# A change to a kernel

A Trainium2 kernel in raw Bass. Each change is traced through the code before it is run; then its result is given, and at the end why.

## The inputs

From the reference program:

~~~python
kernel_name = 'mk_macaron_d4_jaxref_r8_2a4abe'
~~~

The reference program's inputs, by name, type and shape:

~~~text
L0_attn_w: float32 [16, 256, 128]
L0_attn_Wq: float32 [128, 128]
L0_attn_Wk: float32 [128, 128]
L0_attn_Wv: float32 [128, 128]
L0_attn_Wr: float32 [128, 128]
L0_attn_u_bias: float32 [16, 8]
L0_attn_v_bias: float32 [16, 8]
L0_ffn_bn_gamma: float32 [128]
L0_ffn_bn_beta: float32 [128]
L0_ffn_w_q: float32 [2048, 128]
L0_ffn_keys_p: float32 [8, 32, 2, 128]
L0_ffn_down: float32 [8192, 128]
L0_ffn_up: float32 [8192, 128]
L1_attn_W_qkv: float32 [384, 128]
L1_attn_W_o: float32 [128, 128]
L1_ffn_wqkv: float32 [2, 128, 1536]
L1_ffn_q_scale: float32 [2, 64]
L1_ffn_k_scale: float32 [2, 64]
L1_ffn_wo: float32 [2, 512, 128]
L1_ffn_ln_g: float32 [2, 128]
L1_ffn_ln_b: float32 [2, 128]
L1_ffn_w1: float32 [2, 128, 682]
L1_ffn_b1: float32 [2, 682]
L1_ffn_w2: float32 [2, 341, 128]
L1_ffn_b2: float32 [2, 128]
L2_attn_W_q: float32 [128, 128]
L2_attn_W_k: float32 [128, 128]
L2_attn_W_v: float32 [128, 128]
L2_attn_b_q: float32 [128]
L2_attn_b_k: float32 [128]
L2_attn_b_v: float32 [128]
L2_ffn_router_w: float32 [128, 64]
L2_ffn_gate_w: float32 [64, 128, 64]
L2_ffn_up_w: float32 [64, 128, 64]
L2_ffn_down_w: float32 [64, 64, 128]
L2_ffn_shared_gate_w: float32 [128, 64]
L2_ffn_shared_up_w: float32 [128, 64]
L2_ffn_shared_down_w: float32 [64, 128]
L3_attn_latent_queries: float32 [1, 64, 16, 8]
L3_attn_W_k: float32 [128, 128]
L3_attn_W_v: float32 [128, 128]
L3_attn_W_g: float32 [1024, 128]
L3_attn_W_p: float32 [128, 128]
L3_ffn_w_gate: int32 [384, 128]
L3_ffn_w_up: int32 [384, 128]
L3_ffn_w_down: int32 [128, 384]
~~~

## The kernel

This version passes the check below. Parts that the changes do not touch are left out, as marked.

~~~python
from contextlib import ExitStack
import numpy as np
import concourse.bass as bass
from concourse import mybir
F32 = mybir.dt.float32
I32 = mybir.dt.int32
U32 = mybir.dt.uint32
ALU = mybir.AluOpType
ACT = mybir.ActivationFunctionType
AX = mybir.AxisListType.X
ds = bass.ds
P = 128
D = 128
NB = 16
L = 256
# ... lines 16 to 55 left out
    turn = np.zeros((D, 2, L))
# ... lines 57 to 79 left out
    half = np.arange(0, 64, 2, dtype=f)
    inv = (1.0 / 10000.0 ** (half / f(64))).astype(f).astype(np.float64)
    base = ((half + 0.4 * 64) / (1.4 * 64)).astype(np.float64)
# ... lines 83 to 105 left out
    return eng.dma_start(dst, src, allow_slow_non_contiguous=True).then_inc(sem, 16)
# ... lines 107 to 110 left out
        turned = ph.ps("turned", [P, NBLK, BLK])
        loaded = [ph.sem(f"loaded{q}") for q in range(4)]
        turned_up = ph.sem("turned_up")
        rows = x.rearrange("b (u p) c -> p (b u) c", p=P)
# ... lines 115 to 139 left out
        rows = ph.sb("rows", [P, NT, D])
        turned = ph.ps("turned", [P, NBLK, BLK])
# ... lines 142 to 175 left out
        at = [slice(s * BLK, (s + 1) * BLK) for s in range(NBLK)]
# ... lines 177 to 180 left out
        src = hs if learned else X
# ... lines 182 to 242 left out
    scale = D ** -0.5
# ... lines 244 to 247 left out
        S, E = ph.sb("S", [P, 2, L]), ph.sb("E", [P, 2, L])
        ET = ph.sb("ET", [P, 2, 2, P])
        least, total, share = (ph.sb(n, [P, 2]) for n in ("least", "total", "share"))
# ... lines 251 to 254 left out
        SC, TU = ph.ps("SC", [P, 2, 512]), ph.ps("TU", [P, 2, 512])
# ... lines 256 to 258 left out
        sm = {n: ph.sem(n) for n in names}
# ... lines 260 to 320 left out
                    dve.tensor_copy(xs[:, :], XN[:, seq]).then_inc(sm["staged"], 1)
# ... lines 322 to 349 left out
def head_attention(nc, tag, kind, R, XN, A, W, ident):
    nh, width, strip, ostrip, scale = HEADS[kind], WIDTH[kind], STRIP, OUT_STRIP[kind], SCALE[kind]
# ... lines 352 to 356 left out
    keys = (lambda t: L) if kind == "rel" else (lambda t: P * (t + 1))
# ... lines 358 to 361 left out
    with Phase(nc, tag) as ph:
# ... lines 363 to 365 left out
        S, E = ph.sb("S", [P, RS, L]), ph.sb("E", [P, RE, L])
        ET = ph.sb("ET", [P, RT, 2, P])
        least, total, share = (ph.sb(n, [P, 2 * NU]) for n in ("least", "total", "share"))
        oT = ph.sb("oT", [P, GO, L])
        PJ = ph.ps("PJ", [P, 2, 512])
        SC = ph.ps("SC", [P, NSC, 512])
        TU = ph.ps("TU", [P, NTU, 512])
        OT = ph.ps("OT", [P, 2, 512])
        wq, wk, wv = (ph.sb(n, [P, VW]) for n in ("wq", "wk", "wv"))
        wo = ph.sb("wo", [P, GO, D])
# ... lines 376 to 380 left out
            qk, rest1, rest2 = (ph.sb(n, [P, 2, L]) for n in ("qk", "rest1", "rest2"))
            part = ph.sb("part", [P, 3, 2, L], BF)
# ... lines 383 to 385 left out
        if kind == "rel":
            qv = ph.sb("qv", [P, 2, L])
            TP = ph.ps("TP", [P, 512])
            ub, vb = ph.sb("ub", [P, 1]), ph.sb("vb", [P, 1])
            wr = ph.sb("wr", [P, nh, 2, P])
            turn = ph.sb("turn", [P, 2, L])
# ... lines 392 to 409 left out
        sm = {n: ph.sem(n) for n in names}
# ... lines 411 to 429 left out
        with nc.Block() as block:
# ... lines 431 to 490 left out
                def stage(q):
                    if not isinstance(q, int) or q > 0:
                        pool.wait_ge(sm["v_made"], q)
                        pool.sem_inc(sm["passed"], 1)
                    pool.tensor_copy(xs[:, :], XN[:, ds(q * L, L)]).then_inc(sm["staged"], 1)
# ... lines 496 to 501 left out
                def split(q):
                    n = 5 * q
                    pool.wait_ge(sm["qk_ready"], q + 1)
                    if not isinstance(q, int) or q > 0:
                        pool.wait_ge(sm["spread_made"], G * q)
                    pool.sem_inc(sm["passed"], 1)
                    pool.tensor_copy(part[:, 0, :, :], qk[:, :, :]).then_inc(sm["split"], 1)
                    pool.wait_ge(sm["split"], n + 1)
                    pool.tensor_tensor(rest1[:, :, :], qk[:, :, :], part[:, 0, :, :], ALU.subtract).then_inc(sm["split"], 1)
                    pool.wait_ge(sm["split"], n + 2)
                    pool.sem_inc(sm["passed"], 1)
                    pool.tensor_copy(part[:, 1, :, :], rest1[:, :, :]).then_inc(sm["split"], 1)
                    pool.wait_ge(sm["split"], n + 3)
                    pool.tensor_tensor(rest2[:, :, :], rest1[:, :, :], part[:, 1, :, :], ALU.subtract).then_inc(sm["split"], 1)
                    pool.wait_ge(sm["split"], n + 4)
                    pool.sem_inc(sm["passed"], 1)
                    pool.tensor_copy(part[:, 2, :, :], rest2[:, :, :]).then_inc(sm["split"], 1)
# ... lines 519 to 523 left out
                        pool.tensor_tensor(qk[:, :, :], parts[:, 0, :, :], parts[:, 1, :, :], ALU.add).then_inc(sm["qk_ready"], 1)
# ... lines 525 to 547 left out
                def body(g, j):
                    if kind == "rel":
                        rel_step(g, j)
                    prepare(*ahead(g, j))
# ... lines 552 to 698 left out
                def body(g, j):
                    if kind == "rel" and j % 2 == 0:
                        make_a(j // 2 + 1, 2 * nh * g)
                    score(g, j)
                    if j >= turn_lag:
                        turn_up(g, j - turn_lag)
                    if j >= value_lag:
                        value(g, j - value_lag)
                    prepare(*ahead(g, j))
                    if j >= NU:
                        epilogue(*behind(g, j))
# ... lines 710 to 719 left out
            def _(act):
# ... lines 721 to 752 left out
                def raise_up(g, j):
# ... lines 754 to 758 left out
                    act.activation(E[:, j % RE, 0:nk], S[:, j % RS, 0:nk], ACT.Exp, bias=least[:, at:at + 1],
                                   scale=-1.0, accum_out=total[:, at:at + 1]).then_inc(sm["exped"], 1)
                def share_out(g, j):
                    n, nk, at = units(g, j), keys(j % 2), j % (2 * NU)
                    act.wait_ge(sm["summed"], n + 1)
                    act.activation(E[:, j % RE, 0:nk], E[:, j % RE, 0:nk], ACT.Copy,
                                   scale=share[:, at:at + 1]).then_inc(sm["shared"], 1)
# ... lines 766 to 772 left out
                def body(g, j):
                    prepare(*ahead(g, j))
                    if j % NU == NU // 2 + value_lag:
                        copy_output(2 * g + j // NU, 0)
                    if j >= NU and j % NU == value_lag:
                        copy_output(2 * g + j // NU - 1, 1)
                    if j >= exp_lag:
                        raise_up(g, j - exp_lag)
                    if kind == "win":
                        if j >= share_lag:
                            share_out(g, j - share_lag)
                    elif j >= turn_lag:
                        copy_turned(g, j - turn_lag)
                steps(act, prepare, body)
            @block.vector
            def _(dve):
                dve.sem_inc(sm["added"], 1)
# ... lines 790 to 794 left out
                def stage(q):
                    dve.tensor_copy(xs[0:64, :], XN[0:64, ds(q * L, L)])
                    dve.tensor_copy(xs[64:P, 1:L], XN[64:P, ds(q * L, L - 1)]).then_inc(sm["staged"], 1)
                def split(q, n):
                    if n == 0:
                        dve.wait_ge(sm["qk_ready"], q + 1)
                        if not isinstance(q, int) or q > 0:
                            dve.wait_ge(sm["spread_made"], G * q)
                    else:
                        dve.wait_ge(sm["split"], 5 * q + n)
                    whole, rest = (qk, rest1, rest2)[n // 2], (rest1, rest2, None)[n // 2]
                    if n % 2 == 0:
                        dve.tensor_copy(part[:, n // 2, :, :], whole[:, :, :]).then_inc(sm["split"], 1)
                    else:
                        dve.tensor_tensor(rest[:, :, :], whole[:, :, :], part[:, n // 2, :, :], ALU.subtract).then_inc(sm["split"], 1)
                def prepare(q, parity, s):
                    later = not isinstance(q, int) or q > 0
                    if small and s == 14:
                        dve.wait_ge(sm["projected"], q + 1)
                        if kind == "rel":
                            src = PJ[:, 0, :]
                            dve.tensor_scalar(qv[:, parity, :], src[:, 0:L], vb[:, 0:1], None, ALU.add)
                            dve.tensor_scalar(qk[:, 0, :], src[:, 0:L], ub[:, 0:1], None, ALU.add)
                            dve.tensor_copy(qk[:, 1, :], src[:, L:2 * L]).then_inc(sm["qk_ready"], 1)
# ... lines 819 to 851 left out
                        dve.tensor_tensor(R[:, ds(e * L, L)], PJ[:, 0, 0:L], R[:, ds(e * L, L)], ALU.add).then_inc(sm["added"], 1)
# ... lines 853 to 858 left out
                def shift(g, j):
                    n, t = units(g, j), j % 2
                    nk = keys(t)
                    if kind == "rel":
                        dve.wait_ge(sm["bd_ready"], n + 1)
                        add = bd[:, t, :]
                    else:
                        dve.wait_ge(sm["scored"], n + 1)
                        add = mask[:, t, 0:nk]
                    if j >= RS:
                        dve.wait_ge(sm["exped"], n - RS + 1)
                    dve.sem_inc(sm["passed"], 1)
# ... lines 871 to 873 left out
                def copy_turned(g, j):
                    n, nk = units(g, j), keys(j % 2)
                    dve.wait_ge(sm["turned"], n + 1)
                    if j >= RT:
                        dve.wait_ge(sm["valued"], n - RT + 1)
                    dve.tensor_copy(ET[:, j % RT, 0:nk // P, :],
                                    TU[:, j % NTU, 0:nk].rearrange("p (c q) -> p c q", q=P)).then_inc(sm["turned_copied"], 1)
                def share_out(g, j):
                    n, nk, at = units(g, j), keys(j % 2), j % (2 * NU)
                    dve.wait_ge(sm["exped"], n + 1)
                    dve.reciprocal(share[:, at:at + 1], total[:, at:at + 1]).then_inc(sm["summed"], 1)
# ... lines 885 to 887 left out
                    dve.tensor_scalar(E[:, j % RE, 0:nk], E[:, j % RE, 0:nk], share[:, at:at + 1], None,
                                      ALU.mult).then_inc(sm["shared"], 1)
                def mask_products(g, j):
                    n, t = units(g, j), j % 2
                    dve.wait_ge(sm["scored"], n + 1)
# ... lines 893 to 897 left out
                def body(g, j):
                    prepare(*ahead(g, j))
                    if j >= NU:
                        epilogue(*behind(g, j))
                    if j >= shift_lag:
                        shift(g, j - shift_lag)
                    if kind == "rel":
                        mask_products(g, j)
                    if j >= share_lag:
                        share_out(g, j - share_lag)
                    if kind == "win" and j >= turn_lag:
                        copy_turned(g, j - turn_lag)
                    if kind == "rel" and j % 2 == 0:
                        make_parts(j // 2 + 1, 2 * nh * g)
                if kind == "win":
                    dve.wait_ge(sm["cleared"], 1)
                    stage(0)
# ... lines 915 to 918 left out
                for j in range(START):
                    body(0, j)
                with dve.Fori(0, NB // 2) as g:
                    for j in range(START, 2 * NU + START):
                        body(g, j)
def window_attention(nc, tag, R, A, W, ident):
    NH, HD, VW = 8, 64, 512
    BF = mybir.dt.bfloat16
    with Phase(nc, tag) as ph:
        xs = ph.sb("xs", [P, 2, L])
        wq, wk, wv = (ph.sb(n, [P, VW]) for n in ("wq", "wk", "wv"))
        wo = ph.sb("wo", [P, 4, D])
        tab = ph.sb("tab", [P, 2, 2, 2, HD])
        qs = ph.sb("qs", [P, 2, 2, HD])
# ... lines 933 to 936 left out
        sq, m1, m2 = (ph.sb(n, [P, 2, NH, HD]) for n in ("sq", "m1", "m2"))
        ssum, clipped, log, inv, near, fine = (ph.sb(n, [P, 2, 2 * NH]) for n in ("ssum", "clipped", "log", "inv", "near", "fine"))
        qk = ph.sb("qk", [P, 2, 2, NH, HD])
        QKT = ph.sb("QKT", [P, 2, 4, L])
        E0, E1 = ph.sb("E0", [P, NH, P]), ph.sb("E1", [P, NH, L])
        nmax = ph.sb("nmax", [P, 16])
        ETa, ETb = ph.sb("ETa", [P, 4, P]), ph.sb("ETb", [P, 4, P])
        V = ph.sb("V", [P, 2, 2, NH, HD + 1])
        rec = ph.sb("rec", [P, 16])
        O = ph.sb("O", [P, 2, 4, 2, HD])
# ... lines 947 to 962 stand in the diff
                load(sp, wq[:, :], W["q"], sm["loaded"])
                load(sp, wk[:, :], W["k"], sm["loaded"])
                load(sp, wv[:, :], W["v"], sm["loaded"])
                load(sp, wo[:, :, :], W["o"], sm["loaded"])
                load(sp, tab[:, :, :, :, :], A["xpos_rows"], sm["loaded"])
                load(sp, qs[:, :, :, :], W["qk_scale_rows"], sm["loaded"])
                load(sp, band[:, :, :], A["band"], sm["loaded"])
            @block.gpsimd
            def _(pool):
                pool.memset(xs[:, :, :], 0.0).then_inc(sm["cleared"], 1)
                pool.memset(E1[:, :, :], 0.0).then_inc(sm["cleared"], 1)
                pool.memset(V[:, :, :, :, :], 1.0).then_inc(sm["cleared"], 1)
                pool.memset(back[:, :], 10.0 * float(np.log(2.0))).then_inc(sm["back_set"], 1)
                pool.tensor_copy(identb[:, :], ident[:, :]).then_inc(sm["tables"], 1)
                pool.wait_ge(sm["loaded"], loads)
                pool.wait_ge(sm["cleared"], 3)
                for g in range(4):
                    pool.tensor_copy(mask0[:, g, :], band[:, 0, 0:P]).then_inc(sm["tables"], 1)
                for g in range(2):
                    pool.tensor_copy(mask1[:, g, :], band[:, 1, 64:L]).then_inc(sm["tables"], 1)
# ... lines 983 to 1161 stand in the diff
                    act.wait_ge(sm["maxed"], 3 * n + u + 1)
                    heads, w = (4, P) if u == 0 else (2, 192)
                    at = (0, 8, 12)[u]
                    for b in range(2):
                        for g in range(heads):
                            hh = b * heads + g
# ... lines 1168 to 1218 stand in the diff
                        return tab[:, t, d, :, lo:hi].rearrange("p w (o c) -> p w o c", o=1).broadcast_to([P, 2, NH, hi - lo])
                    dve.tensor_tensor(m1[:, :, :, :], src, table(0, 0, HD), ALU.mult)
# ... lines 1221 to 1230 stand in the diff
                    dve.wait_ge(sm["inverted"], 2 * n + t + 1)
                    dve.tensor_tensor(near[:, t, :], inv[:, t, :], inv[:, t, :], ALU.mult).then_inc(sm["doubled"], 1)
# ... lines 1233 to 1239 stand in the diff
                    dve.wait_ge(sm["scored"], 3 * n + u + 1)
                    heads, w = (4, P) if u == 0 else (2, 192)
                    at = (0, 8, 12)[u]
                    src = S[:, :, 0:heads * w].rearrange("p b (g k) -> p b g k", g=heads)
                    dst = nmax[:, at:at + 2 * heads].rearrange("p (b g) -> p b g", b=2)
                    dve.tensor_reduce(dst, src, AX, ALU.max, negate=True).then_inc(sm["maxed"], 1)
# ... lines 1246 to 1301 stand in the diff
    NC = 3
    width = [min(P, HID - c * P) for c in range(NC)]
    U = 2
    with Phase(nc, tag) as ph:
        wg, wu = ph.sb("wg", [P, HID]), ph.sb("wu", [P, HID])
        wd = ph.sb("wd", [P, NC, D])
        gate_on, hid = ph.sb("gate_on", [P, 2, BLK]), ph.sb("hid", [P, U, NC, BLK])
        G, UP = ph.ps("G", [P, 2, BLK]), ph.ps("UP", [P, 2, BLK])
        OUT = ph.ps("OUT", [P, U, BLK])
        names = "loaded weights_ready gate_made up_made gated hidden out_made trip_done".split()
        sm = {n: ph.sem(n) for n in names}
# ... lines 1313 to 1318 left out
        with nc.Block() as block:
            @block.sync
            def _(sp):
                if gelu:
# ... lines 1323 to 1326 left out
                    for dst, o in ((ba, 0), (bg, HID)):
                        load(sp, dst[:, 0:2], W["b1"][o:o + 2 * P].rearrange("(c p) -> p c", p=P), sm["loaded"])
                        load(sp, dst[0:width[2], 2:3], W["b1"][o + 2 * P:o + HID].rearrange("(p c) -> p c", c=1), sm["loaded"])
# ... lines 1330 to 1335 left out
            def _(pe):
# ... lines 1337 to 1339 left out
                with pe.Fori(0, NBLK // U) as g:
                    pe.wait_ge(sm["trip_done"], g + 1)
                    def down(s):
                        pe.wait_ge(sm["hidden"], NC * (U * g + s) + NC)
                        for c in range(NC):
                            last = pe.matmul(OUT[:, s, :], wd[0:width[c], c, :], hid[0:width[c], s, c, :],
                                             start=c == 0, stop=c == NC - 1)
                        last.then_inc(sm["out_made"], 1)
                    for k in range(U * NC):
                        s, c = k // NC, k % NC
                        x = XN[:, ds((U * g + s) * BLK, BLK)]
# ... lines 1351 to 1375 left out
            def _(dve):
                dve.sem_inc(sm["trip_done"], 1)
                dve.wait_ge(sm["loaded"], loads)
                if not gelu:
                    for dst, src in ((wg, ig), (wu, iu)):
                        dve.tensor_scalar(dst[:, :], src[:, :], 1.0 / 127.0, None, ALU.mult).then_inc(sm["weights_ready"], 1)
                    dve.tensor_scalar(wd[:, :, :], idn[:, :, :], 1.0 / 127.0, None, ALU.mult).then_inc(sm["weights_ready"], 1)
                with dve.Fori(0, NBLK // U) as g:
                    def residual(s):
                        dve.wait_ge(sm["out_made"], U * g + s + 1)
                        at = ds((U * g + s) * BLK, BLK)
                        if gelu:
                            o = dve.scalar_tensor_tensor(R[:, at], OUT[:, s, :], b2[:, 0:1], R[:, at], ALU.add, ALU.add)
                        else:
                            o = dve.scalar_tensor_tensor(R[:, at], OUT[:, s, :], 0.5, R[:, at], ALU.mult, ALU.add)
                        if s == U - 1:
                            o.then_inc(sm["trip_done"], 1)
# ... lines 1393 to 1411 left out
def latent_attention(nc, tag, X, XN, A, W, ident):
    scale = 8 ** -0.5
    NP_ = 8
    with Phase(nc, tag) as ph:
# ... lines 1416 to 1431 left out
        PJ, PV = ph.ps("PJ", [P, 512]), ph.ps("PV", [P, 512])
        SC, GA, TR = ph.ps("SC", [P, 2, 512]), ph.ps("GA", [P, 2, 512]), ph.ps("TR", [P, 2, 512])
# ... lines 1434 to 1436 left out
        sm = {n: ph.sem(n) for n in names}
# ... lines 1438 to 1441 left out
        with nc.Block() as block:
# ... lines 1443 to 1527 left out
            def _(act):
                def copy_values(n):
                    act.wait_ge(sm["v_made"], n + 1)
                    act.activation(V[:, :], PV[:, 0:P], ACT.Copy).then_inc(sm["v_copied"], 1)
# ... lines 1532 to 1534 left out
                def exponentials(n):
                    act.wait_ge(sm["s2_made"], n + 1)
                    act.activation(pr[:, :, :], s2[:, :, :], ACT.Exp).then_inc(sm["s_exped"], 1)
                    act.wait_ge(sm["g1_made"], 4 * n + 4)
                    act.activation(g2[:, 1, :, :], g1[:, 1, :, :], ACT.Exp, scale=scale).then_inc(sm["g_exped"], 1)
# ... lines 1540 to 1559 left out
                dve.sem_inc(sm["added"], 1)
                dve.wait_ge(sm["loaded"], loads)
                def stage(q):
                    if not isinstance(q, int):
                        dve.wait_ge(sm["g_made"], 4 * q)
                    dve.tensor_copy(xs[:, :], XN[:, ds(q * L, L)]).then_inc(sm["staged"], 1)
                    for n in range(2):
                        o = dve.tensor_copy(xopen[:, n, :], XN[:, ds(q * L + n * P, 64)])
                    o.then_inc(sm["staged"], 1)
# ... lines 1569 to 1615 left out
                    dve.tensor_tensor(X[:, at], PJ[:, 0:L], X[:, at], ALU.add).then_inc(sm["added"], 1)
def product_key_experts(nc, tag, X, XN, A, W, ident, eps):
    NH, NK, E = 8, 32, 1024
    U = 2
    NU = U * NH
    RING, W_RING = 8, 4
    with Phase(nc, tag) as ph:
        wq = ph.sb("wq", [P, 16, P])
        keys = ph.sb("keys", [P, 2, NH, NK])
# ... lines 1625 to 1635 left out
        S, sg, w = ph.sb("S", [P, RING, E]), ph.sb("sg", [P, RING, E]), ph.sb("w", [P, W_RING, E])
# ... lines 1637 to 1641 left out
        OUT = ph.ps("OUT", [P, 512])
        names = ("loaded stats moments sds invs scales negs affine fused_made fused_ready normed sim_made sim_copied "
                 "tops cands bests summed sigm weighed w_turned h_made h_on mixed out_made added passed").split()
        sm = {n: ph.sem(n) for n in names}
# ... lines 1646 to 1675 left out
                    pe.wait_ge(sm["normed"], tile + 1)
# ... lines 1677 to 1742 left out
                dve.sem_inc(sm["added"], 1)
# ... lines 1744 to 1793 left out
                    dve.scalar_tensor_tensor(X[:, at], OUT[:, 0:U * P], 0.5, X[:, at], ALU.mult, ALU.add).then_inc(sm["added"], 1)
NE, CAP = 64, 64
NPAIRS = NE // 2
def routed_experts(nc, tag, X, XN, A, W, ident, rows_dram):
    NPAIR = NE // 2
    with ExitStack() as keep:
        place = keep.enter_context(nc.sbuf_tensor(f"{tag}_place", [P, NT, NE], F32))
        vals = keep.enter_context(nc.sbuf_tensor(f"{tag}_vals", [P, NT, NPAIR, 3], F32))
# ... lines 1802 to 1813 left out
        rows = ph.sb("rows", [P, U, P])
# ... lines 1815 to 1818 left out
        before = ph.sb("before", [P, 2, NE])
# ... lines 1820 to 1822 left out
        sm = {n: ph.sem(n) for n in names}
# ... lines 1824 to 1932 left out
        R = 6
        hot = ph.sb("hot", [P, R, GE * CAP], BF)
        part = ph.sb("part", [P, NT, NPAIRS, 9], BF)
# ... lines 1936 to 1940 left out
        sm = {n: ph.sem(n) for n in names}
# ... lines 1942 to 1953 left out
                dve.tensor_copy(p9[:, :, 0:3], v3).then_inc(sm["split"], 1)
                dve.wait_ge(sm["split"], 1)
                dve.tensor_tensor(r1, v3, p9[:, :, 0:3], ALU.subtract).then_inc(sm["split"], 1)
                dve.wait_ge(sm["split"], 2)
                dve.tensor_copy(p9[:, :, 3:6], r1).then_inc(sm["split"], 1)
                dve.wait_ge(sm["split"], 3)
                dve.tensor_tensor(r2, r1, p9[:, :, 3:6], ALU.subtract).then_inc(sm["split"], 1)
                dve.wait_ge(sm["split"], 4)
                dve.tensor_copy(p9[:, :, 6:9], r2).then_inc(sm["split"], 1)
# ... lines 1963 to 2010 left out
        sm = {n: ph.sem(n) for n in names}
# ... lines 2012 to 2093 left out
        R = 4
        hot = ph.sb("hot", [P, R, BLK], BF)
        part = ph.sb("part", [P, 3, NPAIR, P], BF)
# ... lines 2097 to 2102 left out
        sm = {n: ph.sem(n) for n in names}
# ... lines 2104 to 2293 left out
~~~

## The check

Each version is built for the chip and then run in the instruction-level simulator with its race detector on. The run must end, and the outputs must be finite and agree with the reference within bounds. A version can fail by a data race, a semaphore race, a deadlock, NaN or inf, wrong values, a read of memory that it has not written, or a refusal by the build. The simulator fills memory that was never written with NaN and refuses most reads of bytes that still belong to an earlier tile.

## Change 1, to the kernel above

~~~diff
--- before.py
+++ after.py
@@ -947,16 +947,28 @@
         oT = ph.sb("oT", [P, 4, L])
         PJ, S, TU, OV = (ph.ps(n, [P, 2, 512]) for n in ("PJ", "S", "TU", "OV"))
         names = ("loaded cleared tables back_set staged qk_made v_made squared m_made ssummed clipped logged inverted "
-                 "doubled halved refined rotated qk_ready turned_qk v_copied scored maxed exped turned0 turned1 copied0 copied1 valued "
-                 "recips normed final added").split()
+                 "doubled halved refined rotated qk_ready v_copied scored maxed exped turned0 turned1 copied0 "
+                 "copied1 valued recips normed final added").split()
         sm = {n: ph.sem(n) for n in names}
         loads = 16 * 7
+        LAST = NB - 1
         flat = (lambda ap: ap.rearrange("p w (h c) -> p w h c", c=HD))
-        def later(n):
-            return not isinstance(n, int) or n > 0
-        FIRST, USES = 2, 6
+        def first(n):
+            return isinstance(n, int) and n == 0
+        def last_one(n):
+            return isinstance(n, int) and n == LAST
         def use(n, k):
-            return FIRST + USES * n + k
+            if first(n) and k == 0:
+                return 2
+            if last_one(n) and k > 3:
+                k -= 1
+            return 1 + 6 * n + k
+        def sequences(engine, body):
+            body(0, 0)
+            with engine.Fori(0, (NB - 2) // 2) as i:
+                for odd in range(2):
+                    body(2 * i + 1 + odd, 1 - odd)
+            body(LAST, LAST % 2)
         with nc.Block() as block:
             @block.sync
             def _(sp):
@@ -983,179 +995,176 @@
                 for t in range(2):
                     pool.tensor_tensor(tab[:, t, :, :, :], tab[:, t, :, :, :], qs[:, :, :, :], ALU.mult).then_inc(sm["tables"], 1)
                 def stage(n, par):
-                    if isinstance(n, int):
-                        pool.wait_ge(sm["tables"], 9)
-                    else:
-                        pool.wait_ge(sm["v_made"], n - 1)
-                        pool.wait_ge(sm["qk_ready"], 2 * n - 1)
                     pool.tensor_copy(xs[0:64, par, :], R[0:64, ds(n * L, L)]).then_inc(sm["staged"], 1)
                     pool.tensor_copy(xs[64:P, par, 1:L], R[64:P, ds(n * L, L - 1)]).then_inc(sm["staged"], 1)
-                def rotate(n, t):
-                    pool.wait_ge(sm["staged"], 4 if isinstance(n, int) else 2 * n + 2 + 2 * t)
+                def rotate(n, t, turned):
                     pool.wait_ge(sm["m_made"], 2 * n + t + 1)
-                    if not isinstance(n, int) or (n > 0):
-                        pool.wait_ge(sm["turned_qk"], 2 * n + t - 1)
+                    if not first(n):
+                        pool.wait_ge(sm["turned0"], turned)
                     pool.tensor_tensor(qk[:, t, :, :, :], m1[:, :, :, :], m2[:, :, :, :], ALU.add).then_inc(sm["rotated"], 1)
+                def scale(n, t):
                     pool.wait_ge(sm["rotated"], 2 * n + t + 1)
                     pool.wait_ge(sm["refined"], 2 * n + t + 1)
                     one = qk[:, t, :, :, :].rearrange("p w h c -> p (w h) c")
-                    scale = fine[:, t, :].rearrange("p (h o) -> p h o", o=1).broadcast_to([P, 2 * NH, HD])
-                    pool.tensor_tensor(one, one, scale, ALU.mult).then_inc(sm["qk_ready"], 1)
+                    share = fine[:, t, :].rearrange("p (h o) -> p h o", o=1).broadcast_to([P, 2 * NH, HD])
+                    pool.tensor_tensor(one, one, share, ALU.mult).then_inc(sm["qk_ready"], 1)
+                pool.wait_ge(sm["tables"], 9)
                 stage(0, 0)
                 stage(1, 1)
-                rotate(0, 0)
-                rotate(0, 1)
-                rotate(1, 0)
-                with pool.Fori(0, NB // 2) as i:
-                    for par in range(2):
-                        n = 2 * i + par
-                        stage(n + 2, par)
-                        rotate(n + 1, 1)
-                        rotate(n + 2, 0)
+                pool.wait_ge(sm["staged"], 4)
+                rotate(0, 0, 0)
+                scale(0, 0)
+                rotate(0, 1, 0)
+                scale(0, 1)
+                rotate(1, 0, 1)
+                def sequence(n, par):
+                    if last_one(n):
+                        return
+                    pool.wait_ge(sm["v_made"], n + 1)
+                    pool.wait_ge(sm["rotated"], 2 * n + 3)
+                    stage(n + 2, par)
+                    pool.wait_ge(sm["staged"], 2 * n + 6)
+                    scale(n + 1, 0)
+                    rotate(n + 1, 1, use(n, 0))
+                    scale(n + 1, 1)
+                    rotate(n + 2, 0, use(n, 3) + 1)
+                sequences(pool, sequence)
             @block.tensor
             def _(pe):
                 pe.wait_ge(sm["loaded"], loads)
                 pe.wait_ge(sm["tables"], 9)
                 pe.wait_ge(sm["cleared"], 3)
                 def project(n, par, t):
-                    if t == 0:
-                        pe.wait_ge(sm["staged"], 2 * n + 2)
-                        if later(n):
-                            pe.wait_ge(sm["v_copied"], n)
-                    else:
-                        pe.wait_ge(sm["m_made"], 2 * n + 1)
                     x = xs[:, par, t * P:(t + 1) * P]
+                    pe.wait_ge(sm["staged"], 2 * n + 2)
                     pe.matmul(PJ[:, 0, :], x, wq[:, :], start=True, stop=True)
                     pe.matmul(PJ[:, 1, :], x, wk[:, :], start=True, stop=True).then_inc(sm["qk_made"], 1)
                 def values(n, par):
-                    pe.wait_ge(sm["m_made"], 2 * n + 2)
+                    pe.wait_ge(sm["squared"], 2 * n + 3)
                     for t in range(2):
                         last = pe.matmul(PJ[:, t, :], xs[:, par, t * P:(t + 1) * P], wv[:, :], start=True, stop=True)
                     last.then_inc(sm["v_made"], 1)
                 def score(n, u):
-                    if later(n):
+                    if not (first(n) and u == 0):
                         pe.wait_ge(sm["exped"], 3 * n + u)
-                    elif u > 0:
-                        pe.wait_ge(sm["exped"], u)
                     t, heads, w = (0, 4, P) if u == 0 else (1, 2, 192)
-                    first = 0 if u < 2 else 2
+                    base = 0 if u < 2 else 2
                     for b in range(2):
                         m = mask0[:, :, :] if u == 0 else mask1[:, :, :]
                         pe.matmul(S[:, b, 0:heads * w], identb[:, :], m, start=True, stop=False, skip_group_check=True)
                     for g in range(heads):
                         for b in range(2):
                             rows = slice(64 * b, 64 * b + 64)
-                            last = pe.matmul(S[:, b, g * w:(g + 1) * w], QKT[rows, 0, first + g, t * P:(t + 1) * P],
-                                             QKT[rows, 1, first + g, t * 64:t * 64 + w], start=False, stop=True,
+                            last = pe.matmul(S[:, b, g * w:(g + 1) * w], QKT[rows, 0, base + g, t * P:(t + 1) * P],
+                                             QKT[rows, 1, base + g, t * 64:t * 64 + w], start=False, stop=True,
                                              skip_group_check=True)
                     last.then_inc(sm["scored"], 1)
-                def source(u, k):
-                    if u == 0:
-                        return [E0[:, 4 * k + i, :] for i in range(4)]
-                    return [E1[:, 4 * (u - 1) + 2 * k + i // 2, i % 2 * P:(i % 2 + 1) * P] for i in range(4)]
                 def turn(bank, at, blocks):
                     if not (isinstance(at, int) and at == 0):
                         pe.wait_ge(sm[f"copied{bank}"], at)
                     for i, block_ in enumerate(blocks):
                         last = pe.transpose(TU[:, bank, i * P:(i + 1) * P], block_, ident[:, :])
                     last.then_inc(sm[f"turned{bank}"], 1)
-                    return last
                 def turn_unit(n, u):
                     pe.wait_ge(sm["exped"], 3 * n + u + 1)
-                    if u < 2:
-                        turn(0, use(n, u), source(u, 0))
-                        turn(1, use(n, u), source(u, 1))
-                    else:
-                        turn(1, use(n, 3), source(u, 0))
-                        turn(0, use(n, 4), source(u, 1))
-                def turn_qk(n, t, at1, at0):
+                    for k in range(2):
+                        if u == 0:
+                            blocks = [E0[:, 4 * k + i, :] for i in range(4)]
+                        else:
+                            blocks = [E1[:, 4 * (u - 1) + 2 * k + i // 2, i % 2 * P:(i % 2 + 1) * P] for i in range(4)]
+                        turn(k, use(n, 2 * u), blocks)
+                def turn_qk(n, t, at):
                     pe.wait_ge(sm["qk_ready"], 2 * n + t + 1)
-                    turn(1, at1, [qk[:, t, 0, 2 * g:2 * g + 2, :] for g in range(4)])
-                    turn(0, at0, [qk[:, t, 1, 2 * g:2 * g + 2, :] for g in range(4)])
-                    pe.sem_inc(sm["turned_qk"], 1)
+                    turn(1, at, [qk[:, t, 0, 2 * g:2 * g + 2, :] for g in range(4)])
+                    turn(0, at, [qk[:, t, 1, 2 * g:2 * g + 2, :] for g in range(4)])
+                def turn_out(n, at):
+                    pe.wait_ge(sm["normed"], 3 * n + 3)
+                    for t in range(2):
+                        turn(t, at, [O[:, t, g, :, :] for g in range(4)])
+                def output(n, at):
+                    for k in range(2):
+                        pe.wait_ge(sm[f"copied{k}"], at + 1)
+                    for t in range(2):
+                        for g in range(4):
+                            last = pe.matmul(OV[:, 1, t * P:(t + 1) * P], wo[:, g, :], oT[:, g, t * P:(t + 1) * P],
+                                             start=g == 0, stop=g == 3)
+                    last.then_inc(sm["final"], 1)
                 def attend(n, par, u):
                     pe.wait_ge(sm["v_copied"], n + 1)
-                    if u == 0:
-                        pe.wait_ge(sm["added"], n + 1)
                     for k in range(2):
-                        if u < 2:
-                            pe.wait_ge(sm[f"copied{k}"], use(n, u) + 1)
-                        else:
-                            pe.wait_ge(sm[f"copied{1 - k}"], use(n, 3 + k) + 1)
+                        pe.wait_ge(sm[f"copied{k}"], use(n, 2 * u) + 1)
                         ET = (ETa, ETb)[k]
                         if u == 0:
-                            pe.wait_ge(sm["normed"], 4 * n + k + 1)
                             for i in range(4):
                                 last = pe.matmul(OV[:, k, i * 65:(i + 1) * 65], ET[:, i, :], V[:, par, 0, 2 * i + k, :],
                                                  start=True, stop=True)
-                            last.then_inc(sm["valued"], 1)
                         else:
-                            if k == 0:
-                                pe.wait_ge(sm["normed"], 4 * n + u + 2)
                             for g in range(2):
                                 h = 2 * g + k
                                 for c in range(2):
                                     last = pe.matmul(OV[:, u - 1, h * 65:(h + 1) * 65], ET[:, 2 * g + c, :],
                                                      V[:, par, c, 4 * (u - 1) + h, :], start=c == 0, stop=c == 1)
-                            if k == 1:
-                                last.then_inc(sm["valued"], 1)
-                def turn_out(n, t, bank, at):
-                    pe.wait_ge(sm["normed"], 4 * n + 2 * t + 4)
-                    turn(bank, at, [O[:, t, g, :, :] for g in range(4)])
-                def output(n):
-                    pe.wait_ge(sm["copied0"], use(n, 2) + 1)
-                    pe.wait_ge(sm["copied1"], use(n, 5) + 1)
-                    pe.wait_ge(sm["added"], n + 1)
-                    for t in range(2):
-                        for g in range(4):
-                            last = pe.matmul(OV[:, t, 260:388], wo[:, g, :], oT[:, g, t * P:(t + 1) * P], start=g == 0, stop=g == 3)
-                    last.then_inc(sm["final"], 1)
+                    last.then_inc(sm["valued"], 1)
                 project(0, 0, 0)
+                pe.wait_ge(sm["squared"], 1)
                 project(0, 0, 1)
-                values(0, 0)
-                turn_qk(0, 0, 0, 0)
+                pe.wait_ge(sm["squared"], 2)
+                project(1, 1, 0)
+                turn_qk(0, 0, 0)
                 pe.wait_ge(sm["copied0"], 1)
                 pe.wait_ge(sm["copied1"], 1)
                 score(0, 0)
-                project(1, 1, 0)
-                turn_qk(0, 1, 1, 1)
-                with pe.Fori(0, NB // 2) as i:
-                    for par in range(2):
-                        n = 2 * i + par
-                        pe.wait_ge(sm["copied0"], use(n, 0))
-                        pe.wait_ge(sm["copied1"], use(n, 0))
-                        score(n, 1)
+                values(0, 0)
+                turn_qk(0, 1, 1)
+                def sequence(n, par):
+                    pe.wait_ge(sm["copied0"], use(n, 0))
+                    pe.wait_ge(sm["copied1"], use(n, 0))
+                    score(n, 1)
+                    turn_unit(n, 0)
+                    if not last_one(n):
+                        pe.wait_ge(sm["v_copied"], n + 1)
                         project(n + 1, 1 - par, 1)
-                        turn_unit(n, 0)
-                        attend(n, par, 0)
-                        score(n, 2)
+                    if not first(n):
+                        turn_out(n - 1, use(n, 1))
+                    attend(n, par, 0)
+                    score(n, 2)
+                    turn_unit(n, 1)
+                    pe.wait_ge(sm["normed"], 3 * n + 1)
+                    if not first(n):
+                        output(n - 1, use(n, 1))
+                    if not last_one(n):
+                        turn_qk(n + 1, 0, use(n, 3))
+                        pe.wait_ge(sm["squared"], 2 * n + 4)
+                        project(n + 2, par, 0)
+                    attend(n, par, 1)
+                    if not last_one(n):
+                        pe.wait_ge(sm["copied0"], use(n, 3) + 1)
+                        pe.wait_ge(sm["copied1"], use(n, 3) + 1)
+                        score(n + 1, 0)
+                    turn_unit(n, 2)
+                    if not last_one(n):
                         values(n + 1, 1 - par)
-                        turn_unit(n, 1)
-                        attend(n, par, 1)
-                        turn_out(n, 0, 0, use(n, 2))
-                        turn_qk(n + 1, 0, use(n, 2), use(n, 3))
-                        pe.wait_ge(sm["copied1"], use(n, 2) + 1)
-                        pe.wait_ge(sm["copied0"], use(n, 3) + 1)
-                        score(n + 1, 0)
-                        project(n + 2, par, 0)
-                        turn_unit(n, 2)
-                        attend(n, par, 2)
-                        turn_qk(n + 1, 1, use(n, 4), use(n, 5))
-                        turn_out(n, 1, 1, use(n, 5))
-                        output(n)
+                        turn_qk(n + 1, 1, use(n, 5))
+                    if not first(n):
+                        pe.wait_ge(sm["added"], n)
+                    attend(n, par, 2)
+                sequences(pe, sequence)
+                turn_out(LAST, use(LAST, 5))
+                output(LAST, use(LAST, 5))
             @block.scalar
             def _(act):
+                act.preload_act_table_set("natural_log_exp_and_others")
                 act.wait_ge(sm["back_set"], 1)
                 def square(n, t):
-                    act.wait_ge(sm["qk_made"], 2 * n + t + 1)
-                    if later(n) or t > 0:
+                    act.wait_ge(sm["m_made"], 2 * n + t + 1)
+                    if not (first(n) and t == 0):
                         act.wait_ge(sm["ssummed"], 2 * n + t)
                     act.activation(sq[:, :, :, :], flat(PJ[:, :, :]), ACT.Square).then_inc(sm["squared"], 1)
                 def invert(n, t):
                     act.wait_ge(sm["clipped"], 2 * n + t + 1)
                     act.activation(log[:, t, :], clipped[:, t, :], ACT.Ln, scale=2.0 ** 20).then_inc(sm["logged"], 1)
                     act.wait_ge(sm["logged"], 2 * n + t + 1)
-                    if later(n):
+                    if not first(n):
                         act.wait_ge(sm["refined"], 2 * n + t - 1)
                     act.activation(inv[:, t, :], log[:, t, :], ACT.Exp, scale=-0.5, bias=back[:, 0:1]).then_inc(sm["inverted"], 1)
                 def exponentials(n, u):
@@ -1168,51 +1177,53 @@
                             out = E0[:, hh, :] if u == 0 else E1[:, 4 * (u - 1) + hh, 64:L]
                             last = act.activation(out, S[:, b, g * w:(g + 1) * w], ACT.Exp, bias=nmax[:, at + hh:at + hh + 1])
                     last.then_inc(sm["exped"], 1)
-                def copy(at, dst):
-                    act.wait_ge(sm["turned0"], at + 1)
-                    act.activation(dst, TU[:, 0, :].rearrange("p (i c) -> p i c", i=4), ACT.Copy).then_inc(sm["copied0"], 1)
+                def copy(bank, at, dst):
+                    act.wait_ge(sm[f"turned{bank}"], at + 1)
+                    act.activation(dst, TU[:, bank, :].rearrange("p (i c) -> p i c", i=4), ACT.Copy).then_inc(sm[f"copied{bank}"], 1)
                 def copy_values(n, par):
                     act.wait_ge(sm["v_made"], n + 1)
                     act.activation(V[:, par, :, :, 0:HD], flat(PJ[:, :, :]), ACT.Copy).then_inc(sm["v_copied"], 1)
-                def keys(t):
-                    return QKT[:, 1, :, t * P:(t + 1) * P]
-                act.preload_act_table_set("natural_log_exp_and_others")
+                def half(w, t):
+                    return QKT[:, w, :, t * P:(t + 1) * P]
                 act.wait_ge(sm["cleared"], 3)
                 square(0, 0)
                 invert(0, 0)
                 square(0, 1)
-                copy_values(0, 0)
                 invert(0, 1)
-                copy(0, keys(0))
+                copy(0, 0, half(1, 0))
                 exponentials(0, 0)
                 square(1, 0)
-                copy(1, keys(1))
+                copy_values(0, 0)
+                copy(0, 1, half(1, 1))
                 invert(1, 0)
-                with act.Fori(0, NB // 2) as i:
-                    for par in range(2):
-                        n = 2 * i + par
-                        copy(use(n, 0), ETa[:, :, :])
-                        exponentials(n, 1)
+                def sequence(n, par):
+                    copy(0, use(n, 0), ETa[:, :, :])
+                    exponentials(n, 1)
+                    if not first(n):
+                        copy(0, use(n, 1), oT[:, :, 0:P])
+                    if not last_one(n):
                         square(n + 1, 1)
-                        copy(use(n, 1), ETa[:, :, :])
-                        exponentials(n, 2)
+                    copy(0, use(n, 2), ETa[:, :, :])
+                    exponentials(n, 2)
+                    if not last_one(n):
                         invert(n + 1, 1)
+                        copy(1, use(n, 3), half(0, 0))
+                        copy(0, use(n, 3), half(1, 0))
+                        square(n + 2, 0)
+                    copy(0, use(n, 4), ETa[:, :, :])
+                    if not last_one(n):
+                        exponentials(n + 1, 0)
+                        copy(0, use(n, 5), half(1, 1))
                         copy_values(n + 1, 1 - par)
-                        copy(use(n, 2), oT[:, :, 0:P])
-                        copy(use(n, 3), keys(0))
-                        copy(use(n, 4), ETb[:, :, :])
-                        exponentials(n + 1, 0)
-                        square(n + 2, 0)
-                        copy(use(n, 5), keys(1))
                         invert(n + 2, 0)
+                sequences(act, sequence)
+                copy(0, use(LAST, 5), oT[:, :, 0:P])
             @block.vector
             def _(dve):
-                dve.sem_inc(sm["normed"], 2)
-                dve.sem_inc(sm["added"], 1)
                 dve.wait_ge(sm["tables"], 9)
                 def multiply(n, t):
-                    dve.wait_ge(sm["squared"], 2 * n + t + 1)
-                    if later(n) or t > 0:
+                    dve.wait_ge(sm["qk_made"], 2 * n + t + 1)
+                    if not (first(n) and t == 0):
                         dve.wait_ge(sm["rotated"], 2 * n + t)
                     src = flat(PJ[:, :, :])
                     def table(d, lo, hi):
@@ -1221,10 +1232,10 @@
                     dve.tensor_tensor(m2[:, :, :, 0:32], src[:, :, :, 32:HD], table(1, 0, 32), ALU.mult)
                     dve.tensor_tensor(m2[:, :, :, 32:HD], src[:, :, :, 0:32], table(1, 32, HD), ALU.mult).then_inc(sm["m_made"], 1)
                 def sum_squares(n, t):
+                    dve.wait_ge(sm["squared"], 2 * n + t + 1)
                     dve.tensor_reduce(ssum[:, t, :], sq[:, :, :, :].rearrange("p w h c -> p (w h) c"), AX, ALU.add).then_inc(sm["ssummed"], 1)
                     dve.wait_ge(sm["ssummed"], 2 * n + t + 1)
-                    if later(n):
-                        dve.wait_ge(sm["logged"], 2 * n + t - 1)
+                    if not first(n):
                         dve.wait_ge(sm["refined"], 2 * n + t - 1)
                     dve.tensor_scalar(clipped[:, t, :], ssum[:, t, :], 1e-24, None, ALU.max).then_inc(sm["clipped"], 1)
                 def refine(n, t):
@@ -1233,7 +1244,7 @@
                     dve.wait_ge(sm["doubled"], 2 * n + t + 1)
                     dve.scalar_tensor_tensor(near[:, t, :], near[:, t, :], -0.5, clipped[:, t, :], ALU.mult, ALU.mult).then_inc(sm["halved"], 1)
                     dve.wait_ge(sm["halved"], 2 * n + t + 1)
-                    if later(n):
+                    if not first(n):
                         dve.wait_ge(sm["qk_ready"], 2 * n + t - 1)
                     dve.scalar_tensor_tensor(fine[:, t, :], near[:, t, :], 1.5, inv[:, t, :], ALU.add, ALU.mult).then_inc(sm["refined"], 1)
                 def largest(n, u):
@@ -1246,56 +1257,70 @@
                 def copy(at, dst):
                     dve.wait_ge(sm["turned1"], at + 1)
                     dve.tensor_copy(dst, TU[:, 1, :].rearrange("p (i c) -> p i c", i=4)).then_inc(sm["copied1"], 1)
-                def normalize(n, k):
-                    bank = (0, 1, 0, 1)[k]
-                    dst = O[:, 0, :, k, :] if k < 2 else O[:, 1, 2 * (k - 2):2 * (k - 1), :, :].rearrange("p g b c -> p (g b) c")
-                    src = OV[:, bank, 0:260].rearrange("p (h c) -> p h c", c=65)
-                    dve.wait_ge(sm["valued"], 4 * n + k + 1)
-                    dve.reciprocal(rec[:, 4 * k:4 * k + 4], src[:, :, 64]).then_inc(sm["recips"], 1)
-                    dve.wait_ge(sm["recips"], 4 * n + k + 1)
-                    share = rec[:, 4 * k:4 * k + 4].rearrange("p (h o) -> p h o", o=1).broadcast_to([P, 4, HD])
-                    dve.tensor_tensor(dst, src[:, :, 0:HD], share, ALU.mult).then_inc(sm["normed"], 1)
+                def normalize(n, u):
+                    dve.wait_ge(sm["valued"], 3 * n + u + 1)
+                    if u == 0:
+                        src = OV[:, :, 0:260].rearrange("p k (h c) -> p k h c", c=65)
+                        part = rec[:, 0:8].rearrange("p (k h) -> p k h", k=2)
+                        dst = O[:, 0, :, :, :].rearrange("p g k c -> p k g c")
+                        dve.reciprocal(part, src[:, :, :, 64]).then_inc(sm["recips"], 1)
+                        dve.wait_ge(sm["recips"], 3 * n + 1)
+                        share = rec[:, 0:8].rearrange("p (k h o) -> p k h o", k=2, o=1).broadcast_to([P, 2, 4, HD])
+                        dve.tensor_tensor(dst, src[:, :, :, 0:HD], share, ALU.mult).then_inc(sm["normed"], 1)
+                    else:
+                        src = OV[:, u - 1, 0:260].rearrange("p (h c) -> p h c", c=65)
+                        part = rec[:, 4 + 4 * u:8 + 4 * u]
+                        dst = O[:, 1, 2 * (u - 1):2 * u, :, :].rearrange("p g b c -> p (g b) c")
+                        dve.reciprocal(part, src[:, :, 64]).then_inc(sm["recips"], 1)
+                        dve.wait_ge(sm["recips"], 3 * n + u + 1)
+                        share = part.rearrange("p (h o) -> p h o", o=1).broadcast_to([P, 4, HD])
+                        dve.tensor_tensor(dst, src[:, :, 0:HD], share, ALU.mult).then_inc(sm["normed"], 1)
                 def residual(n):
                     dve.wait_ge(sm["final"], n + 1)
-                    at = R[:, ds(n * L, L)].rearrange("p (t c) -> p t c", t=2)
-                    dve.tensor_tensor(at, OV[:, :, 260:388], at, ALU.add).then_inc(sm["added"], 1)
+                    at = R[:, ds(n * L, L)]
+                    dve.tensor_tensor(at, OV[:, 1, 0:L], at, ALU.add).then_inc(sm["added"], 1)
                 def queries(t):
                     return QKT[:, 0, :, t * P:(t + 1) * P]
                 multiply(0, 0)
                 sum_squares(0, 0)
+                refine(0, 0)
                 multiply(0, 1)
-                refine(0, 0)
                 sum_squares(0, 1)
                 refine(0, 1)
                 copy(0, queries(0))
+                multiply(1, 0)
                 largest(0, 0)
-                multiply(1, 0)
+                sum_squares(1, 0)
                 copy(1, queries(1))
-                sum_squares(1, 0)
-                refine(1, 0)
-                with dve.Fori(0, NB // 2) as i:
-                    for par in range(2):
-                        n = 2 * i + par
-                        largest(n, 1)
-                        copy(use(n, 0), ETb[:, :, :])
+                def sequence(n, par):
+                    largest(n, 1)
+                    copy(use(n, 0), ETb[:, :, :])
+                    if not last_one(n):
+                        refine(n + 1, 0)
                         multiply(n + 1, 1)
-                        normalize(n, 0)
-                        normalize(n, 1)
+                    if not first(n):
+                        copy(use(n, 1), oT[:, :, P:L])
+                    normalize(n, 0)
+                    largest(n, 2)
+                    copy(use(n, 2), ETb[:, :, :])
+                    if not last_one(n):
                         sum_squares(n + 1, 1)
-                        largest(n, 2)
-                        copy(use(n, 1), ETb[:, :, :])
-                        normalize(n, 2)
-                        copy(use(n, 2), queries(0))
+                    if not first(n):
+                        residual(n - 1)
+                    if not last_one(n):
                         refine(n + 1, 1)
+                        multiply(n + 2, 0)
+                    normalize(n, 1)
+                    if not last_one(n):
                         largest(n + 1, 0)
-                        copy(use(n, 3), ETa[:, :, :])
-                        multiply(n + 2, 0)
-                        normalize(n, 3)
-                        copy(use(n, 4), queries(1))
+                    copy(use(n, 4), ETb[:, :, :])
+                    if not last_one(n):
                         sum_squares(n + 2, 0)
-                        copy(use(n, 5), oT[:, :, P:L])
-                        residual(n)
-                        refine(n + 2, 0)
+                        copy(use(n, 5), queries(1))
+                    normalize(n, 2)
+                sequences(dve, sequence)
+                copy(use(LAST, 5), oT[:, :, P:L])
+                residual(LAST)
 def gated_ffn(nc, tag, kind, R, XN, W):
     gelu = kind == "gelu"
     HID = 341 if gelu else 384
~~~

### Trace

1. The diff by hunk.
- Names: `turned_qk` is dropped. `first`, `last_one`, `use` and `sequences` replace the uniform loop by peeled n=0, a Fori of 7 trips of two, and peeled n=15.
- Pool: `stage` loses its waits; `rotate` and `scale` are split; waits move to `turned0`.
- PE: new order; turn_out and output of n-1 run inside n; the projection goes to `OV[:, 1, 0:256]`; `valued` is 3 per n.
- ACT: `square` now follows `m_made`; copies take bank 0, plus one bank 1 copy.
- DVE: `multiply` follows `qk_made`; `normalize` is 3 per n; `residual(n-1)` moves inside n.

2. Parity in `sequences`. body(0,0); the Fori gives n=1+2i with par 1 and n=2+2i with par 0, up to n=14 at i=6; then body(15, 1). All 16 run. But `sequence` for n=14 calls stage(16), project(16,·,0), square(16,0), multiply(16,0) and so on, because `last_one` is true only at 15. What does stage(16) read? `R[0:64, ds(16*L, L)]`, columns 4096..4351. The old loop staged n+2 up to 17, so R was already read at sequences 16 and 17; its width is in lines left out, and the new reach is smaller. The DVE `residual` never reaches 16.

3. Slot numbering `use`. For n=0: k=0→2, k=1→2, k=2→3, k=3→4, k=4→5, k=5→6. n=1: k=0→7 through 5→12. n=15: k=0→91, 1→92, 2→93, 3→94, 4→94, 5→95.
Turns on each bank on PE: preamble qk(0,0) at 0, qk(0,1) at 1. n=0: unit0 at 2; no turn_out; unit1 use(0,2)=3; qk(1,0) at 4; unit2 at 5; qk(1,1) at 6. n=1: unit0 7, out(0) 8, unit1 9, qk(2,0) 10, unit2 11, qk(2,1) 12. n=15: unit0 91, out(14) 92, unit1 93, unit2 94, out(15) 95. Consistent, with no gap.

4. Copies of bank 0 on ACT: 0, 1, then n=0: 2, 3, `copy(0, use(n, 3), half(1, 0))` 4, 5, 6. n=1: 7..12. n=15: 91, 92, 93, 94, 95. But `copy(1, use(n, 3), half(0, 0))` is ACT on bank 1, increments `copied1`. DVE bank 1: 0, 1, 2, 3, (4 by ACT), 5, 6. Does `copied1` get two unordered incrementers? DVE's slot 3 increments before PE's turn at 4, which waits copied1≥4; ACT's slot 4 needs turned1≥5. DVE's slot 5 needs turned1≥6, after PE waits copied1≥5. Increments are chained. Bank 1 collision between ACT and DVE: same chain.

5. PE preamble and PJ. project(0,0,0) → qk_made 1; DVE multiply(0,0) → m_made 1; ACT square → squared 1; PE waits squared≥1, projects (0,1). squared comes after m_made, so both readers are done. project(1,1,0) after squared 2. values(0) waits squared≥3, the third square, of (1,0). ACT `copy_values(0,0)` comes after square(1,0). In n: project(n+1,·,1) waits v_copied n+1. project(n+2,·,0) waits squared 2n+4, square(n+1,1) being index 2n+3, count 2n+4. values(n+1) waits 2n+5, the square of (n+2,0). DVE and ACT never read PJ at once, since square waits m_made. PJ holds.
The n=15 body: projects nothing. From n=14, project(16) at par 0 and no values(16): the last `squared` is 33. values(15) waits 31+... 2*15+3=33. Square(16,0) is made in n=14, so it meets.

6. Preamble deadlock test. ACT: square(0,0), invert(0,0), square(0,1) needs m_made 2 and ssummed 1. DVE: multiply(0,0), sum_squares(0,0) (squared 1), refine(0,0) (needs inverted 1: ACT's invert follows clipped 1), then multiply(0,1) needs qk_made 2 (squared 1, fine) and rotated 1. Pool rotate(0,0) waits m_made 1, then scale(0,0) waits refined 1. Good. sum_squares(0,1), refine(0,1); ACT invert(0,1). DVE copy(0) needs turned1≥1: PE project(1,1,0) (squared 2), then turn_qk(0,0) with qk_ready 1. ACT copy(0,0) likewise. DVE multiply(1,0) needs qk_made 3, rotated 2: Pool rotate(0,1) has m_made 2 and no turned wait at first. Then largest(0,0) needs scored 1: PE score(0,0) needs copied0, copied1 ≥1. ACT exponentials(0,0) needs maxed 1. square(1,0) needs m_made 3, ssummed 2. sum_squares(1,0) squared 3. PE values(0) squared 3, ACT copy_values v_made 1. PE turn_qk(0,1) needs qk_ready 2, copied ≥1. ACT copy(0,1), DVE copy(1). ACT invert(1,0) needs clipped 3, DVE's sum_squares(1,0): refined≥1, fine. Pool rotate(1,0,1): turned0≥1, m_made 3.

7. Body n=0. PE: copied ≥2, score(0,1) needs exped 1; turn_unit(0,0); v_copied 1; project(1,0... par 1, t1) qk_made 4. DVE largest(0,1); copy 2; refine(1,0) needs inverted 3; multiply(1,1) needs qk_made 4, rotated 3. ACT copy 2, exponentials(0,1) (maxed 2), square(1,1) (m_made 4, ssummed 3), copy use(0,2)=3. PE attend(0,0): copied ≥3 → valued 1; score(0,2) exped 2; turn_unit(0,1) exped 2, copied 3. DVE normalize(0,0), largest(0,2), copy 3, sum_squares(1,1) squared 4. PE waits normed 1; turn_qk(1,0) qk_ready 3, copied 4. Pool sequence(0): v_made 1, rotated 3, stage(2,0), staged 6, scale(1,0) refined 3, rotate(1,1, use(0,0)=2): turned0≥2, m_made 4; scale(1,1) refined 4. DVE refine(1,1) needs inverted 4: ACT exponentials(0,2), invert(1,1) clipped 4. DVE multiply(2,0) needs qk_made 5, rotated 4. PE project(2,0,0): squared 4, staged 6. PE turn_qk(1,0) before it needs only copied 4. ACT copy(1,4), copy(0,4), square(2,0) m_made 5, ssummed 4. PE attend(0,1): copied ≥4, valued 2; copied ≥5; score(1,0); turn_unit(0,2) exped 3, copied 5; values(1) squared 5; turn_qk(1,1) qk_ready 4, copied 6; attend(0,2). ACT copy 5, exponentials(1,0) maxed 4; DVE normalize(0,1) valued 2, largest(1,0), copy 5, sum_squares(2,0), copy 6, normalize(0,2). ACT copy 6, copy_values(1), invert(2,0). No cycle. Pool rotate(2,0, use(0,3)+1=5): turned0≥5, needs turn_qk(1,0); m_made 5. Closed.

8. Middle n=1. PE score, turn_unit(1,0) at 7, project(2,0,t1), turn_out(0) at 8 waits normed 3: DVE's normalize(0,2) precedes. copied ≥8: DVE copy 7 precedes. attend(1,0): copied ≥8, writes OV banks 0 and 1. Is anything reading OV? normalize(0,2) done by normed 3, waited in turn_out. score(1,2); turn 9 needs copied 9: ACT copies 8 after exponentials(1,1), DVE copies 8 after multiply(2,1). normed ≥4, then output(0): copied ≥9, writes `OV[:, 1, 0:256]`. DVE's normalize(1,0) has finished reading OV by normed 4. residual(0) reads OV bank 1 after final 1. Meanwhile attend(1,1) writes `OV[:, u - 1,...]` = bank 0; no collision with residual. DVE is in order, so normalize(1,1) reads bank 0 after. Does attend(1,1)'s bank 0 write overlap output? Same engine. attend(1,2) writes bank 1: waits added≥1, residual(0) done. Good. At n=0, attend(0,2) bank 1 needs normed 1: waited.

9. ET reuse. attend(n,0) reads ETa/ETb; slot use(n,2) copy writes ETa after turned0, which PE does after attend in order. turned at slot 9 completing implies earlier matmuls complete, since TensorE matmuls complete in program order. Slot 10 is QKT: half(0,0), written while score(n,2) reads t=1? score(n,u>0) reads queries t=1 and keys 64..255. Slot use(n,3) writes keys 0..127 after turned at 10, issued after score(n,2). Slot use(n,5) keys/queries t=1: score(n+1,0) reads t=0 only. Closed.

10. oT: slot 8 written by copies after turned 8; earlier output(n-2) precedes in PE order. O: normalize(1,0) writes `O[:, 0]` after valued, which follows turn_out(0) in PE order. O bank 1 later still. Closed.
V double-buffered: copy_values(n+1) writes the parity last read by attend(n-1,2), issued before values(n+1). Closed.
E0: exponentials(n+1,0) needs maxed 3n+4 ← scored(n+1,0), after turn_unit(n,0). E1: exponentials(n,1) heads 0..3, turn_unit(n-1,1) long past. exponentials(n,2) likewise after turn_unit(n-1,2).

11. S: score(n,u) waits exped 3n+u, the previous unit's exps; those follow maxed, so the reduce is done. nmax: largest(n+1,0) overwrites 0..7; exped for (n,0) precedes, through PE's scored. Closed.

12. m1/m2, qk, sq, fine. multiply waits rotated 2n+t. rotate(n,t) overwrites qk[:,t]: previous turn_qk(n-1,t). rotate(n+1,1,use(n,0)): count use(n,0) means slot use(n,0)-1, which is use(n-1,5), turn_qk(n,1); bank 1 half precedes on PE. For n=0 count 2 → slot 1. rotate(n+2,0,use(n,3)+1): slot use(n,3)= turn_qk(n+1,0). rotate(1,0,1): slot 0. Good. `sq` waits ssummed. near: DVE only; `doubled` and `halved` chain. clipped overwrite: dropped `logged` wait; refined 2n+t-1 implies inverted, thus logged. log overwritten waits clipped 2n+t+1, which DVE raises after its own wait for refined ≥2n+t-1, and so after inverted. Does refine(n,t) read inv before ACT overwrites it? invert waits refined. fine waits qk_ready 2n+t-1. Closed.

13. xs: stage(n+2,par) overwrites xs par after values(n): v_made n+1 follows project(n,·,1). Column 0 of the upper half stays zero. But R read against residual: stage(n+2) reads columns of n+2, residual(n-1) writes others. Is there a same-engine read-after-write on Pool: scale waits rotated. Rotated waits precede stage. Fine.
`ssum` read waits ssummed; `rec` waits recips.

14. Last sequence n=15. PE: copied ≥91: bank 0 slot 90 (use(14,5)=90) ACT copies; score(15,1); turn 91; turn_out(14) normed 45; attend; score(15,2); turn 93; normed 46; output(14); attend(15,1) use(15,2)+1=94; turn_unit(15,2) at 94, added≥15: residual(14) in sequence 15, before normalize(15,1). attend(15,2) copied ≥95. DVE: copy 91, 92, normalize(15,0), copy 93, residual(14), normalize(15,1), copy 94, normalize(15,2), then copy 95, residual. ACT: 91..95. Good. In n=14 invert(16,0), sum_squares(16,0), rotate(32,0): rotate waits m_made 33, made. No scale(16,0) or refine(16,0); none waited. sum_squares(16,0) needs refined 31: refine(15,0) is in n=14? `refine(n + 1, 0)` in n=14 gives 15,0 → refined 31. Good. invert(16,0) waits refined 31 too.
`R` range at 16 remains the one unseen bound.

15. Rules. normalize u=0: `dst` is `O[:, 0]` with shape (128,2,4,64) from "p k g c"; src (128,2,4,64); three free dims. `src[:, :, :, 64]` reads two PSUM banks, one tensor input. O has `[P,2,4,2,HD]`, index g then k: head 2g+k, matching V index 2*i+k. Output OV bank 1 0:256 lies in one bank; residual `[P,256]` both flat. Start flags: output's start on t=1 clears the bank's bits after t=0's group closed; data stay. For attend u=1,2, groups per h are closed in turn. Local `scale` and `half` shadow nothing used; `last` local. `first` as a function: in score the name became `base`.

16. Weighing. No deadlock, unordered access or numbering gap appears. Riskiest is the output write into `OV[:, 1, 0:L]` under normalize and attend(n,2), closed by `pe.wait_ge(sm["normed"], 3 * n + 1)` and `pe.wait_ge(sm["added"], n)`. Left-out allocation of R keeps a little doubt, as do the two incrementers of `copied1`. The forecast is a pass.

Verdict before the run: it passes the check (chance of passing: 77 in 100).

### Result

The version passed the check. It also gave the right result on a Trainium2 chip.

## Why change 1 passed

A near version failed with a data race:

~~~text
RaceCondition: Single-core race (core 0)
WRITE(l1a_att0_qk) without proper synchronization with prior op READ(l1a_att0_qk) which is PE instruction #10725, but this WRITE is only synchronized with PE instructions through #10724.
Prior Instruction I-6867 :  PE Matmult out=[dt.float32@l1a_att0_TU_set:[[1024, 128], [1, 128]]] in=[dt.float32@ident_set:[[128, 128], [1, 128]], dt.float32@l1a_att0_qk_set+512:[[2048, 128], [1, 128]]] start_tensor_calc=True stop_tensor_calc=True is_transpose=True tile_size=(128, 128) tile_position=(0, 0) 
[cut]
~~~

From that version to this one (the hunks that bear on the fault; one other is left out):

~~~diff
--- before.py
+++ after.py
@@ -998,8 +998,8 @@
                     pool.tensor_copy(xs[0:64, par, :], R[0:64, ds(n * L, L)]).then_inc(sm["staged"], 1)
                     pool.tensor_copy(xs[64:P, par, 1:L], R[64:P, ds(n * L, L - 1)]).then_inc(sm["staged"], 1)
-                def rotate(n, t):
+                def rotate(n, t, turned):
                     pool.wait_ge(sm["m_made"], 2 * n + t + 1)
                     if not first(n):
-                        pool.wait_ge(sm["turned_qk"], 2 * n + t - 1)
+                        pool.wait_ge(sm["turned0"], turned)
                     pool.tensor_tensor(qk[:, t, :, :, :], m1[:, :, :, :], m2[:, :, :, :], ALU.add).then_inc(sm["rotated"], 1)
                 def scale(n, t):
@@ -1013,9 +1013,9 @@
                 stage(1, 1)
                 pool.wait_ge(sm["staged"], 4)
-                rotate(0, 0)
+                rotate(0, 0, 0)
                 scale(0, 0)
-                rotate(0, 1)
+                rotate(0, 1, 0)
                 scale(0, 1)
-                rotate(1, 0)
+                rotate(1, 0, 1)
                 def sequence(n, par):
                     if last_one(n):
@@ -1026,7 +1026,7 @@
                     pool.wait_ge(sm["staged"], 2 * n + 6)
                     scale(n + 1, 0)
-                    rotate(n + 1, 1)
+                    rotate(n + 1, 1, use(n, 0))
                     scale(n + 1, 1)
-                    rotate(n + 2, 0)
+                    rotate(n + 2, 0, use(n, 3) + 1)
                 sequences(pool, sequence)
             @block.tensor
@@ -1078,5 +1078,4 @@
                     turn(1, at, [qk[:, t, 0, 2 * g:2 * g + 2, :] for g in range(4)])
                     turn(0, at, [qk[:, t, 1, 2 * g:2 * g + 2, :] for g in range(4)])
-                    pe.sem_inc(sm["turned_qk"], 1)
                 def turn_out(n, at):
                     pe.wait_ge(sm["normed"], 3 * n + 3)
~~~

The easiest place to break is the reuse of `qk`: Pool's `rotate` overwrites `qk[:, t]` while PE's `turn_qk` may still be transposing it. The line that holds is `pool.wait_ge(sm["turned0"], turned)`. `turned0` is raised by `last.then_inc(sm[f"turned{bank}"], 1)` on the last bank 0 transpose, and the bank 1 transposes stand before it on PE.

The near version waited on `turned_qk`, raised by a separate `pe.sem_inc`. The Trainium skill (PSUM) states the rule: a sequencer instruction's increment can fire while the matmul is still in flight, an increment on the matmul itself fires on completion, and matmuls complete in order. The message agrees: the write to `qk` is ordered with PE only through #10724, while #10725 is a transpose reading `qk` at +512, that is t=0, the key half.

The writer is likely `rotate(1, 0)`. Its `m_made` wait of 3 rests on `project(1, 1, 0)`, which this order issues before `turn_qk(0, 0, 0)`. Later rotations have a projection issued after the transposes they overwrite.

The starting kernel had the same `pe.sem_inc`, but there `project(1, 1, 0)` followed `turn_qk(0, 0, 0, 0)`, so `m_made` also covered the read. The present wait of 1 covers slot 0.

The trace in hindsight. The forecast was right. Step 12 decided it: it matched each `turned` count to a `turn_qk` slot, including slot 0 for `rotate(1,0,1)`. It did not note that `m_made` cannot cover that rotation, so the wait there is essential; step 16 named the OV writes as riskiest instead.

Step 7 is false at "needs only copied 4": `turn_qk(1,0)` also waits `qk_ready` 3, as the step itself says earlier. Step 14 is false at "rotate(32,0)": n=14 calls `rotate(16,0)`, whose `m_made` wait is 33.

Step 2 rested on R's width, in lines left out; the pass shows the reach to column 4351 was accepted. The pass also settles step 16's doubt over two engines incrementing `copied1` for the simulator; the chip's right result is one observation.

To carry over. When a reorder moves a producer such as `project(1, 1, 0)` ahead of reads it used to follow, check that the buffer's reuse wait counts an increment attached to the reading matmul or to a later one on PE, not a separate `sem_inc` with no covering wait or drain before it.
